# A change to a kernel

A Trainium2 kernel in raw Bass. Each change is traced through the code before it is run; then its result is given, and at the end why.

## The inputs

From the reference program:

~~~python
kernel_name = 'mk_metaformer_d4_conv_nchw256_r4_5ba5d0'
~~~

The reference program's inputs, by name, type and shape:

~~~text
x: float32 [8, 64, 16, 16]
L0_conv_qkv_w: float32 [192, 64, 1, 1]
L0_conv_qkv_b: float32 [192]
L0_conv_dw3_w: float32 [192, 1, 3, 3]
L0_conv_dw3_b: float32 [192]
L0_conv_pw3_w: float32 [192, 24, 1, 1]
L0_conv_pw3_b: float32 [192]
L0_conv_dw5_w: float32 [192, 1, 5, 5]
L0_conv_dw5_b: float32 [192]
L0_conv_pw5_w: float32 [192, 24, 1, 1]
L0_conv_pw5_b: float32 [192]
L0_conv_proj_w: float32 [64, 192, 1, 1]
L0_conv_proj_b: float32 [64]
L0_ffn_gate_w: float32 [64, 8]
L0_ffn_gate_b: float32 [8]
L0_ffn_W1: float32 [8, 64, 128]
L0_ffn_b1: float32 [8, 128]
L0_ffn_W2: float32 [8, 128, 64]
L0_ffn_b2: float32 [8, 64]
L1_conv_w1: float32 [64, 64, 3, 3]
L1_conv_b1: float32 [64]
L1_conv_w2: float32 [72, 64, 3, 3]
L1_conv_b2: float32 [72]
L1_conv_wd: float32 [64, 64, 3, 3]
L1_ffn_attention_mask: float32 [8, 1, 1, 1024]
L1_ffn_wr: float32 [64, 1]
L1_ffn_br: float32 [1]
L1_ffn_w1: float32 [64, 256]
L1_ffn_b1: float32 [256]
L1_ffn_w2: float32 [256, 64]
L1_ffn_b2: float32 [64]
L2_conv_weight: float32 [256, 64]
L2_conv_bias: float32 [256]
L2_ffn_Wr: float32 [64, 8]
L2_ffn_br: float32 [8]
L2_ffn_W1: float32 [8, 64, 64]
L2_ffn_b1: float32 [8, 64]
L2_ffn_g1: float32 [8, 64]
L2_ffn_be1: float32 [8, 64]
L2_ffn_m1: float32 [8, 64]
L2_ffn_v1: float32 [8, 64]
L2_ffn_W2: float32 [8, 64, 64]
L2_ffn_b2: float32 [8, 64]
L2_ffn_g2: float32 [8, 64]
L2_ffn_be2: float32 [8, 64]
L2_ffn_m2: float32 [8, 64]
L2_ffn_v2: float32 [8, 64]
L2_ffn_Wo: float32 [8, 64, 64]
L2_ffn_bo: float32 [8, 64]
L3_conv_w_in: float32 [64, 1, 3, 3]
L3_conv_b_in: float32 [64]
L3_conv_w_red: float32 [16, 64]
L3_conv_b_red: float32 [16]
L3_conv_w_span: float32 [9, 16]
L3_conv_b_span: float32 [9]
L3_conv_w_out: float32 [64, 1, 3, 3]
L3_conv_b_out: float32 [64]
L3_ffn_gate_w: float32 [64, 8]
L3_ffn_gate_b: float32 [8]
L3_ffn_w1: float32 [8, 64, 256]
L3_ffn_b1: float32 [8, 256]
L3_ffn_w2: float32 [8, 256, 64]
L3_ffn_b2: float32 [8, 64]
~~~

## The kernel

This version passes the check below. Parts that the changes do not touch are left out, as marked.

~~~python
from contextlib import ExitStack
import concourse.bass as bass
import numpy as np
from concourse import mybir
ALU = mybir.AluOpType
ACT = mybir.ActivationFunctionType
F32 = mybir.dt.float32
BF16 = mybir.dt.bfloat16
FP16 = mybir.dt.float16
I32 = mybir.dt.int32
AX = mybir.AxisListType
P = 128
B, C, H, W = 8, 64, 16, 16
NB = B // 2
PIX = H * W
COLS = NB * PIX
HC = COLS // 2
TILES = B * PIX // P
PITCH, PW = H + 2, W + 4
PROWS = 2 + NB * PITCH
AROWS = (NB - 1) * PITCH + H
E = 8
HD = 8
SCALES = 3
SAMPLES = 36
CG = 16
FH0, FH1, FH3 = 128, 256, 256
CAP = -(-5 * B * PIX // (4 * E))
TOPK = PIX // 2 - 1
GSCALE = 4096.0
BIG = 1.0e30
SECTIONS = [
    [("center", P), ("mean32", 32), ("spread", 4 * P), ("ident", P), ("ones", P), ("before", E * E), ("epsc", 1), ("epst", 1), ("epsa", 1), ("epsb", 1)],
    [("wq3", 3 * P), ("bq3", 3), ("wkv", 2 * P), ("bkv", SCALES * 2 * P), ("dw5", 75), ("db5", 3), ("dw3", 27), ("db3", 3),
     ("pwq", 6 * P), ("bqq", 3), ("pwkv", 12 * P), ("proj", 3 * P), ("bproj", 1), ("vkmask", P), ("headmask", 32), ("headspread", 4 * P)],
    [("gate0", 2 * E), ("gb0", E), ("w1_0", E * 2 * FH0), ("b1_0", E), ("w2_0", E * C), ("b2_0", C),
     ("sel24", E)],
    [("c1w", 9 * P), ("c1b", 1), ("c2w", 9 * 144), ("c2b", 72), ("pos", 2 * 72),
     ("qidx", 2), ("wd", 5 * C)],
    [("wr1", 2), ("br1", 1), ("before1", 2 * PIX), ("w1_1", 2 * FH1), ("b1_1", 2), ("w2_1", 2 * C), ("b2_1", 1)],
    [("ssw", 4 * P), ("ssb", 4)],
    [("wr2", E), ("br2", E), ("w1_2", E * P), ("w2_2", E * P), ("wo_2", E * P), ("bn1", 5 * E),
     ("bn2", 5 * E), ("bo2", P)],
    [("dwi", 9), ("dbi", 1), ("red", 32), ("bred", 1), ("span", 9 * P), ("dwo", 9), ("dbo", 1)],
    [("gate3", 2 * E), ("gb3", E), ("tri", P), ("w1_3", E * FH3), ("b1_3", E * 2), ("w2_3", E * 2 * C), ("b2_3", C)],
]
AT = {}
WIDTH = []
for _n, _s in enumerate(SECTIONS):
    _at = 0
    for _name, _cols in _s:
# ... lines 52 to 58 stand in the diff
        def sem(name):
            return ctx.enter_context(nc.semaphore(name))
        X = sb("X", [P, COLS])
        Y = sb("Y", [P, COLS])
        SQ = sb("SQ", [P, COLS])
        SD = sb("SD", [P, COLS])
        wconst = sb("wconst", [P, WIDTH[0]])
        wbuf = [sb(f"wbuf{i}", [P, max(w for n, w in enumerate(WIDTH) if n and n % 2 == i)]) for i in range(2)]
        wsb = [wconst if n == 0 else wbuf[n % 2] for n in range(len(SECTIONS))]
        PS = ctx.enter_context(nc.psum_tensor("PS", [P, 8 * 512], F32))
        def bank(n, cols=512):
            return PS[:, n * 512:n * 512 + cols]
        def wt(name, a=0, n=None, p0=0, p1=P):
            s, at, cols = AT[name]
            n = cols - a if n is None else n
            return wsb[s][p0:p1, at + a:at + a + n]
        x_in = sem("x_in")
        w_in = [sem(f"w_in{n}") for n in range(len(SECTIONS))]
        stored = sem("stored")
        ln_centered, ln_squared, ln_var, ln_sd, ln_rstd, ln_spread, ln_placed, ln_done = (sem(n) for n in (
            "ln_centered", "ln_squared", "ln_var", "ln_sd", "ln_rstd", "ln_spread", "ln_placed", "ln_done"))
        dve_step = sem("dve_step")
        act_step = sem("act_step")
        pool_step = sem("pool_step")
        steps = {"dve": 0, "act": 0, "pool": 0}
        def load_weights(sp, n):
            sp.dma_start(wsb[n][:, 0:WIDTH[n]], packs[n]).then_inc(w_in[n], 16)
        def after(eng, ins):
            steps["dve"] += 1
            ins.then_inc(dve_step, 1)
            eng.wait_ge(dve_step, steps["dve"])
        def after_act(eng, ins):
            steps["act"] += 1
            ins.then_inc(act_step, 1)
            eng.wait_ge(act_step, steps["act"])
        def after_pool(eng, ins):
            steps["pool"] += 1
            ins.then_inc(pool_step, 1)
            eng.wait_ge(pool_step, steps["pool"])
        def ln_pe(pe, n):
# ... lines 99 to 106 left out
            for h in range(2):
                pe.wait_ge(ln_rstd, 2 * n + h + 1)
                for q in range(4):
                    mm = pe.matmul(bank(2 + h)[:, q * P:(q + 1) * P], wt("spread", q * P, P), SD[:, h * P:(h + 1) * P],
# ... lines 111 to 153 left out
        with ExitStack() as sctx, nc.Block() as block:
            QKVP = [sb(f"QKVP{j}", [P, PROWS, PW], F32, sctx) for j in range(3)]
# ... lines 156 to 161 left out
            KSUM = sb("KSUM", [P, SCALES, NB, 32], F32, sctx)
# ... lines 163 to 166 left out
            padded, diag, ones_set, qkv_in, kv_ps, kv_biased, kv_ready, dw3_ps, d3_ready, d5_ready = (sem(n) for n in (
                "padded", "diag", "ones_set", "qkv_in", "kv_ps", "kv_biased", "kv_ready", "dw3_ps", "d3_ready", "d5_ready"))
            qkv_ps, q_ps, q_ready, vk_ps, vk_ready, den_ps, den_out, den_inv, num_ps, num_out, inv_ps, att_ready, proj_ps = (
                sem(n) for n in ("qkv_ps", "q_ps", "q_ready", "vk_ps", "vk_ready", "den_ps", "den_out", "den_inv", "num_ps",
                                 "num_out", "inv_ps", "att_ready", "proj_ps"))
            tap_ready, tap_used, d5a_ready = sem("tap_ready"), sem("tap_used"), sem("d5a_ready")
# ... lines 173 to 175 left out
            def _(sp):
                xv = x_dram.rearrange("(g b) c p -> g c b p", g=2)
                for g in range(2):
                    sp.dma_start(X[C * g:C * g + C, :].rearrange("c (b p) -> c b p", b=NB), xv[g]).then_inc(x_in, 16)
                for n in range(3):
                    load_weights(sp, n)
            @block.gpsimd
            def _(pool):
# ... lines 184 to 188 left out
                for m in range(27):
                    pool.tensor_scalar(DG[:, m, :], wt("ident"), wt("dw3", m, 1), None, ALU.mult).then_inc(diag, 1)
# ... lines 191 to 211 left out
            def _(pe):
# ... lines 213 to 223 left out
                def kv_group(s, g):
# ... lines 225 to 227 left out
                    for i in range(2):
# ... lines 229 to 233 left out
                        else:
                            for j in range(3):
                                r0 = g * PITCH + i * (H // 2)
                                src = D3[j][:, cc] if s == 1 else D5[j][:, r0:r0 + H // 2, :].rearrange("p r w -> p (r w)")
                                mm = pe.matmul(o, src, wt("pwkv", ((s - 1) * 3 + j) * 2 * P, 2 * P),
# ... lines 239 to 281 left out
                def queries(s):
                    for h in range(2):
                        if s == 2:
                            pe.wait_ge(q_ready, 3 + h)
                        for j in range(3):
                            src = D3[j][:, h * HC:(h + 1) * HC] if s == 1 else acc_images(D5[j], h)
                            mm = pe.matmul(bank(4 + h), wt("pwq", ((s - 1) * 3 + j) * P, P), src,
# ... lines 289 to 324 left out
            def _(act):
# ... lines 326 to 330 left out
                for j in range(3):
                    for h in range(2):
                        act.wait_ge(qkv_ps, 2 * j + h + 1)
                        src = bank(qbank[2 * j + h])
                        if j == 0:
                            act.activation(QR[0][:, h * HC:(h + 1) * HC], src, ACT.Relu, bias=wt("bqq", 0, 1)).then_inc(q_ready, 1)
                        act.activation(pair(QKVP[j], h, 2, 2), images(src), ACT.Identity, bias=wt("bq3", j, 1)).then_inc(qkv_in, 1)
                for j in range(3):
                    act.wait_ge(qkv_in, 2 * j + 2)
                    for i in range(GTAPS):
                        m = VTAPS + i
                        src = QKVP[j][:, m // 5:m // 5 + AROWS, m % 5:m % 5 + W]
                        if i == 0:
                            if j >= 2:
                                act.wait_ge(d5_ready, j - 1)
                            act.activation(D5B[j % 2][:, :, :], src, ACT.Identity, bias=wt("db5", j, 1), scale=wt("dw5", j * 25 + m, 1)).then_inc(tap_ready, 1)
# ... lines 347 to 350 left out
                        act.activation(TAP[n % 2][:, :, :], src, ACT.Copy, scale=wt("dw5", j * 25 + m, 1)).then_inc(tap_ready, 1)
# ... lines 352 to 364 left out
                def numerators(s):
                    for bp in range(2):
                        n = 2 * s + bp
                        act.wait_ge(num_ps, n + 1)
                        act.activation(ATT[s][:, bp * HC:(bp + 1) * HC], bank(2), ACT.Copy).then_inc(num_out, 1)
# ... lines 370 to 378 left out
            def _(dve):
# ... lines 380 to 382 left out
                def kv_bias(s):
                    for g in range(NB):
                        n = 4 * s + g
                        dve.wait_ge(kv_ps, n + 1)
                        bias = wt("bkv", s * 2 * P, 2 * P).rearrange("p (o c) -> p o c", o=1).broadcast_to([P, 2, 2 * P])
                        dve.tensor_tensor(KV[:, s, g, :, 0:2 * P], bank(n % 2).rearrange("p (t c) -> p t c", t=2), bias,
                                          ALU.add).then_inc(kv_biased, 1)
                def mask_vk(s):
                    for bp in range(2):
                        n = 2 * s + bp
                        dve.wait_ge(vk_ps, n + 1)
                        for i in range(2):
                            ps = bank(6 + n % 2)[:, i * 129:(i + 1) * 129]
                            dve.tensor_tensor(VK[:, s, 2 * bp + i, :], ps[:, 0:P], wt("vkmask"), ALU.mult)
                            ins = dve.tensor_scalar(KSUM[:, s, 2 * bp + i, :], wt("headmask"), ps[:, P:P + 1], None, ALU.mult)
                        ins.then_inc(vk_ready, 1)
# ... lines 399 to 408 left out
                def depthwise5(j):
                    for m in range(VTAPS):
                        src = QKVP[j][:, m // 5:m // 5 + AROWS, m % 5:m % 5 + W]
                        w = wt("dw5", j * 25 + m, 1)
                        if m == 0:
                            after(dve, dve.tensor_scalar(D5[j][:, :, :], src, w, None, ALU.mult))
                        else:
                            ins = dve.scalar_tensor_tensor(out=D5[j][:, :, :], in0=src, scalar=w, in1=D5[j][:, :, :],
                                                           op0=ALU.mult, op1=ALU.add)
                            if m < VTAPS - 1:
                                after(dve, ins)
                            else:
                                ins.then_inc(d5a_ready, 1)
# ... lines 422 to 441 left out
        def softmax_dve(dve, LG, RED, n, exps, k, summed):
            mx = RED[:, 0:n].rearrange("p (t o) -> p t o", o=1)
            after(dve, dve.tensor_reduce(RED[:, 0:n], LG[:, :, :], AX.X, ALU.max))
            dve.tensor_tensor(LG[:, :, :], LG[:, :, :], mx.broadcast_to([P, n, E]), ALU.subtract).then_inc(exps, 1)
# ... lines 446 to 448 left out
            after(dve, dve.tensor_tensor(LG[:, :, :], LG[:, :, :], mx.broadcast_to([P, n, E]), ALU.mult))
        def rank_dve(dve, PR, CMP, CMP2, RANK):
            shape = [P, TILES, E, E]
            ej = PR[:, :, :].rearrange("p t (o j) -> p t o j", o=1).broadcast_to(shape)
            ee = PR[:, :, :].rearrange("p t (e o) -> p t e o", o=1).broadcast_to(shape)
            low = wt("before").rearrange("p (o e j) -> p o e j", o=1, e=E).broadcast_to(shape)
            dve.tensor_tensor(CMP[:, :, :, :], ej, ee, ALU.is_gt)
            after(dve, dve.tensor_tensor(CMP2[:, :, :, :], ej, ee, ALU.is_equal))
# ... lines 457 to 459 left out
        with ExitStack() as sctx, nc.Block() as block:
            LG = sb("LG", [P, TILES, E], F32, sctx)
# ... lines 462 to 472 left out
            g_ps, g_exp, g_sum, cw_ready, cwt_ps, cwt_in, hid_ps, hid_in, bc_ps, hs_ready, hs_used, f0_ps, cast0, cwt3_ps = (
                sem(n) for n in ("g_ps", "g_exp", "g_sum", "cw_ready", "cwt_ps", "cwt_in", "hid_ps", "hid_in",
                                 "bc_ps", "hs_ready", "hs_used", "f0_ps", "cast0", "cwt3_ps"))
            CH = 4
            zeroed = sem("zeroed")
            @block.sync
            def _(sp):
                load_weights(sp, 3)
# ... lines 481 to 485 left out
            def _(pe):
# ... lines 487 to 493 left out
                for q in range(4):
                    for i in range(4):
                        t = 4 * q + i
                        mm = pe.transpose(bank(q)[0:E, i * P:(i + 1) * P], LG[:, t, :], wt("ident"))
# ... lines 498 to 534 left out
            def _(act):
# ... lines 536 to 540 left out
                for q in range(4):
                    act.wait_ge(cwt_ps, q + 1)
                    act.activation(CWT[0:E, q * HC:(q + 1) * HC], bank(q)[0:E, :], ACT.Copy).then_inc(cwt_in, 1)
                for q in range(2):
                    act.wait_ge(cwt3_ps, q + 1)
                    act.activation(CWT3[0:3 * E, q * 1024:(q + 1) * 1024], bank(4 + q).bitcast(BF16)[0:3 * E, :], ACT.Copy).then_inc(cwt_in, 1)
# ... lines 547 to 552 left out
            def _(dve):
                ln_dve(dve, 1, flat)
                dve.wait_ge(w_in[2], 16)
                sel = wt("sel24").rearrange("p (e o) -> p e o", o=1).broadcast_to([P, E, P])
                dve.tensor_copy(SELB[:, :].rearrange("p (e m) -> p e m", e=E), sel).then_inc(cast0, 1)
                dve.tensor_copy(IDB[:, :], wt("ident"))
                dve.wait_ge(g_ps, 1)
                for bh in range(2):
                    gb = wt("gb0").rearrange("p (o e) -> p o e", o=1).broadcast_to([P, 8, E])
                    raw = bank(4, TILES * E).rearrange("p (r h e) -> p h r e", h=2, e=E)
                    ins = dve.tensor_tensor(LG[:, 8 * bh:8 * bh + 8, :], raw[:, bh], gb, ALU.add)
                after(dve, ins)
                softmax_dve(dve, LG, RED, TILES, g_exp, 1, g_sum)
                rank_dve(dve, LG, CMP, CMP2, RANK)
                after(dve, dve.tensor_scalar(RANK[:, :, :], RANK[:, :, :], 2.0, None, ALU.is_lt))
                dve.tensor_tensor(LG[:, :, :], LG[:, :, :], RANK[:, :, :], ALU.mult).then_inc(cw_ready, 1)
                dve.wait_ge(cw_ready, 1)
                after(dve, dve.tensor_copy(CW3[:, :, 0, :], LG[:, :, :]))
                after(dve, dve.tensor_tensor(RANK[:, :, :], LG[:, :, :], CW3[:, :, 0, :], ALU.subtract))
                after(dve, dve.tensor_copy(CW3[:, :, 1, :], RANK[:, :, :]))
                after(dve, dve.tensor_tensor(RANK[:, :, :], RANK[:, :, :], CW3[:, :, 1, :], ALU.subtract))
                dve.tensor_copy(CW3[:, :, 2, :], RANK[:, :, :]).then_inc(cast0, 1)
                for n in range(E * CH):
                    dve.wait_ge(hid_in, n + 1)
                    dve.wait_ge(bc_ps, n + 1)
                    if n >= 4:
                        dve.wait_ge(hs_used, n - 3)
                    dve.tensor_tensor(HS[:, n % 4, :], bank(5 + n % 3), HID[:, n % 2, :], ALU.mult).then_inc(hs_ready, 1)
                for bp in range(2):
                    c = slice(bp * HC, (bp + 1) * HC)
                    dve.wait_ge(f0_ps, bp + 1)
                    dve.tensor_tensor(X[:, c], bank(bp), X[:, c], ALU.add)
        with ExitStack() as sctx, nc.Block() as block:
            VTA = sb("VTA", [P, 5, TILES * P], F32, sctx)
            front = VTA[:, :, :].rearrange("p n c -> p (n c)")
            YP = front[:, 0:PROWS * PW].rearrange("p (r w) -> p r w", w=PW)
            shifted = [front[:, PROWS * (PW + k * W):PROWS * (PW + (k + 1) * W)].rearrange("p (r w) -> p r w", w=W) for k in range(5)]
            XS, HS3 = shifted[0:2], shifted[2:5]
            GX = sb("GX", [P, 2, 2, NB, 4, P], FP16, sctx)
            PY = sb("PY", [P, TILES, 72], F32, sctx)
            BASE = sb("BASE", [P, TILES, 72], F32, sctx)
            U0 = sb("U0", [P, TILES, 72], F32, sctx)
            U1 = sb("U1", [P, TILES, 72], F32, sctx)
            WC = sb("WC", [P, SAMPLES, TILES, 4], F32, sctx)
# ... lines 597 to 616 stand in the diff
            def _(pool):
                pool.memset(YP[:, :, :], 0.0).then_inc(y_pad, 1)
                for k in range(3):
                    pool.memset(HS3[k][:, :, :], 0.0).then_inc(h_pad, 1)
                for s in range(SAMPLES):
                    pool.wait_ge(u_ready, s + 1)
                    after_pool(pool, pool.tensor_tensor(V1[:, :, :, :], U[s % 2][:, :, 0:2, :], U[s % 2][:, :, 2:4, :], ALU.add))
                    if s >= 16 and s % 8 == 0:
                        pool.wait_ge(vt_ps, 4 * (s // 8 - 1))
                    pool.tensor_tensor(VAL[:, (s // 8) % 2, :, s % 8, :], V1[:, :, 0, :], V1[:, :, 1, :], ALU.add).then_inc(val_ready, 1)
                    steps["pool"] += 0
                    pool.wait_ge(val_ready, s + 1)
            @block.tensor
            def _(pe):
                ln_pe(pe, 2)
                pe.wait_ge(w_in[3], 16)
                for h in range(2):
                    pe.wait_ge(ln_done, 5 + h)
                    for m in range(9):
                        mm = pe.matmul(bank(4 + h), wt("c1w", m * P, P), pair(YP, h, 1 + m // 3, 1 + m % 3),
                                       start=(m == 0), stop=(m == 8))
                    mm.then_inc(c1_ps, 1)
                pe.wait_ge(xs_ready, 2)
                for n in range(2 * NB):
                    bl, qh = n // 2, n % 2
                    if n >= 4:
                        pe.wait_ge(gx_done, n - 3)
                    for k in range(4):
                        r0 = bl * PITCH + 2 + qh * (H // 2) + k // 2
                        src = XS[k % 2][:, r0:r0 + H // 2, :].rearrange("p r w -> p (r w)")
                        mm = pe.transpose(bank(n % 4)[:, k * P:(k + 1) * P], src, wt("ident"))
                    mm.then_inc(gx_ps, 1)
                pe.wait_ge(h_in, 6)
                pe.wait_ge(gx_done, 2 * NB)
                for g in range(NB):
                    for i in range(2):
                        for m in range(9):
                            r0 = g * PITCH + i * (H // 2) + 1 + m // 3
                            src = HS3[m % 3][:, r0:r0 + H // 2, :].rearrange("p r w -> p (r w)")
                            mm = pe.matmul(bank(g)[:, i * 144:(i + 1) * 144], src, wt("c2w", m * 144, 144),
                                           start=(m == 0), stop=(m == 8))
                    mm.then_inc(c2_ps, 1)
                pe.wait_ge(idx_ready, 1)
                for q in range(2):
# ... lines 661 to 676 stand in the diff
                    for half in range(2):
                        if s >= 2:
                            pe.wait_ge(u_ready, s - 1)
                        for i in range(8):
                            t = 8 * half + i
                            o = bank(4 + 2 * (s % 2) + half)[:, i * 64:(i + 1) * 64]
                            for qh in range(2):
                                for part in range(2):
                                    src = GX[:, part, qh, i // 2, :, half * C + g * CG:half * C + (g + 1) * CG]
                                    mm = pe.matmul(o, OH[:, s % 2, qh, t * P:(t + 1) * P], src,
                                                   start=(qh == 0 and part == 0), stop=(qh == 1 and part == 1))
                    mm.then_inc(ga_ps, 1)
                def contract(ch):
                    ns = min(8, SAMPLES - 8 * ch)
                    rows = ns * CG
# ... lines 692 to 721 stand in the diff
                act.wait_ge(w_in[3], 16)
                act.wait_ge(h_pad, 3)
                for h in range(2):
                    act.wait_ge(c1_ps, h + 1)
                    for k in range(3):
                        a, b = max(0, 1 - k), min(W, W + 1 - k)
                        act.activation(pair(HS3[k], h, 2, 0)[:, :, :, a:b], images(bank(4 + h))[:, :, :, a + k - 1:b + k - 1],
                                       ACT.Identity, bias=wt("c1b")).then_inc(h_in, 1)
                for n in range(2 * NB):
                    bl, qh = n // 2, n % 2
                    act.wait_ge(gx_ps, n + 1)
                    act.activation(GX[:, 0, qh, bl, :, :], bank(n % 4).rearrange("p (k c) -> p k c", k=4), ACT.Copy,
                                   scale=GSCALE).then_inc(gx_hi, 1)
# ... lines 735 to 759 stand in the diff
                ln_dve(dve, 2, padded_y)
                dve.wait_ge(w_in[3], 16)
# ... lines 762 to 770 stand in the diff
                    dve.scalar_tensor_tensor(out=GX[:, 1, qh, bl, :, :].rearrange("p k c -> p (k c)"), in0=bank(n % 4), scalar=GSCALE,
                                             in1=GX[:, 0, qh, bl, :, :].rearrange("p k c -> p (k c)"), op0=ALU.mult,
                                             op1=ALU.subtract).then_inc(gx_done, 1)
                bias = wt("c2b").rearrange("p (o q k) -> p o q k", o=1, q=1).broadcast_to([P, 2, 2, 72])
                for g in range(NB):
                    dve.wait_ge(c2_ps, g + 1)
                    o = PY[:, :, :].rearrange("p (h r) k -> p h r k", h=2)[:, :, 2 * g:2 * g + 2, :]
                    ins = dve.tensor_tensor(o, bank(g, 288).rearrange("p (r h k) -> p h r k", r=2, h=2), bias, ALU.add)
                after(dve, ins)
                pos = wt("pos").rearrange("p (o h k) -> p o h k", o=1, h=2).broadcast_to([P, B, 2, 72])
                pyv = PY[:, :, :].rearrange("p (b h) k -> p b h k", h=2)
                after(dve, dve.tensor_tensor(pyv, pyv, pos, ALU.add))
                after(dve, dve.tensor_scalar(BASE[:, :, :], PY[:, :, :], -0.5, 0.0, ALU.add, ALU.max))
                after(dve, dve.tensor_scalar(BASE[:, :, :], BASE[:, :, :], float(H - 2), 8388608.0, ALU.min, ALU.add))
                after(dve, dve.tensor_scalar(BASE[:, :, :], BASE[:, :, :], -8388608.0, None, ALU.add))
                after(dve, dve.scalar_tensor_tensor(out=IDX[:, :, :], in0=BASE[:, :, 0:36], scalar=float(W), in1=BASE[:, :, 36:72],
                                                    op0=ALU.mult, op1=ALU.add))
                dve.tensor_tensor(PY[:, :, :], PY[:, :, :], BASE[:, :, :], ALU.subtract).then_inc(idx_ready, 1)
                dve.wait_ge(idx_ready, 1)
                dve.tensor_scalar(U0[:, :, :], PY[:, :, :], -1.0, 1.0, ALU.mult, ALU.add)
                after(dve, dve.tensor_scalar(U1[:, :, :], PY[:, :, :], -1.0, 2.0, ALU.mult, ALU.add))
                dve.scalar_tensor_tensor(out=U0[:, :, :], in0=PY[:, :, :], scalar=1.0, in1=U0[:, :, :], op0=ALU.add, op1=ALU.min)
                after(dve, dve.scalar_tensor_tensor(out=U1[:, :, :], in0=PY[:, :, :], scalar=0.0, in1=U1[:, :, :],
                                                    op0=ALU.add, op1=ALU.min))
                dve.tensor_scalar(U0[:, :, :], U0[:, :, :], 0.0, None, ALU.max)
                after(dve, dve.tensor_scalar(U1[:, :, :], U1[:, :, :], 0.0, None, ALU.max))
                for k in range(4):
                    wy = (U0, U1)[k // 2][:, :, 0:36].rearrange("p t s -> p s t")
                    wx = (U0, U1)[k % 2][:, :, 36:72].rearrange("p t s -> p s t")
# ... lines 800 to 810 stand in the diff
                    if s >= 2:
                        dve.wait_ge(val_ready, s - 1)
                    for half in range(2):
                        o = U[s % 2][:, 8 * half:8 * half + 8, :, :].rearrange("p t k c -> p (t k) c")
                        src = bank(4 + 2 * (s % 2) + half).rearrange("p (k c) -> p k c", c=CG)
                        w = WC[:, s, 8 * half:8 * half + 8, :].rearrange("p t (k o) -> p (t k) o", o=1).broadcast_to([P, 32, CG])
                        ins = dve.tensor_tensor(o, src, w, ALU.mult)
                    ins.then_inc(u_ready, 1)
                compare(0)
                for s in range(SAMPLES):
                    if s + 1 < SAMPLES:
                        compare(s + 1)
# ... lines 823 to 829 stand in the diff
            WSEL = sb("WSEL", [P, TILES], F32, sctx)
            CNT = sb("CNT", [P, 2, TILES], F32, sctx)
            JUNK = sb("JUNK", [P, 2, TILES, PIX], F32, sctx)
            DIAG = sb("DIAG", [P, TILES, P], F32, sctx)
            DIAG2 = sb("DIAG2", [P, TILES, P], F32, sctx)
            WMB = sb("WMB", [P, COLS], F32, sctx)
            HID = sb("HID1", [P, 4, HC], F32, sctx)
            w_ps, dg_ready, row_ps, dg2_ready, wm_ps, wm_in, hid_ps, hid_in, hid_used, f_ps = (sem("s4_" + n) for n in (
                "w_ps", "dg_ready", "row_ps", "dg2_ready", "wm_ps", "wm_in", "hid_ps", "hid_in", "hid_used", "f_ps"))
            UNITS = [(bh, bp, m) for bp in range(2) for m in range(2) for bh in range(2)]
            @block.sync
            def _(sp):
                load_weights(sp, 5)
            @block.tensor
            def _(pe):
                ln_pe(pe, 3)
                pe.wait_ge(w_in[4], 16)
                for r in range(TILES // 2):
                    pe.wait_ge(ln_done, 7 + r // NB)
                    mm = pe.matmul(bank(4)[:, r * 2:(r + 1) * 2], Y[:, r * P:(r + 1) * P], wt("wr1"), start=True, stop=True)
                mm.then_inc(w_ps, 1)
                for q in range(4):
                    pe.wait_ge(dg_ready, q + 1)
                    pe.matmul(bank(q), wt("ones"), DIAG[:, 4 * q:4 * q + 4, :], start=True, stop=True).then_inc(row_ps, 1)
                pe.wait_ge(dg2_ready, 1)
                for bp in range(2):
                    for bh in range(2):
                        q = 2 * bh + bp
                        mm = pe.matmul(bank(6 + bp)[C * bh:C * bh + C, :], wt("ones", 0, C), DIAG2[:, 4 * q:4 * q + 4, :],
                                       start=True, stop=True)
# ... lines 860 to 878 left out
            def _(act):
                ln_act(act, 3, "epst")
                act.wait_ge(w_in[4], 16)
                for bp in range(2):
                    act.wait_ge(wm_ps, bp + 1)
                    act.activation(WMB[:, bp * HC:(bp + 1) * HC], bank(6 + bp), ACT.Copy).then_inc(wm_in, 1)
# ... lines 885 to 890 left out
            def _(dve):
# ... lines 892 to 894 left out
                for bh in range(2):
                    raw = bank(4, TILES).rearrange("p (r h) -> p h r", h=2)
                    ins = dve.tensor_scalar(WCOL[:, 8 * bh:8 * bh + 8], raw[:, bh], wt("br1"), None, ALU.add)
                after(dve, ins)
                for t in range(TILES):
                    ins = dve.tensor_scalar(DIAG[:, t, :], wt("ident"), WCOL[:, t:t + 1], None, ALU.mult)
                    if t % 4 == 3:
                        ins.then_inc(dg_ready, 1)
                for t in range(TILES):
# ... lines 904 to 906 left out
                    ins = dve.scalar_tensor_tensor(out=JUNK[:, 1, t, :], in0=row, scalar=WCOL[:, t:t + 1],
                                                   in1=wt("before1", (t % 2) * PIX, PIX), op0=ALU.is_equal, op1=ALU.mult,
                                                   accum_out=CNT[:, 1, t:t + 1])
                after(dve, ins)
# ... lines 911 to 913 left out
                for t in range(TILES):
                    ins = dve.tensor_scalar(DIAG2[:, t, :], wt("ident"), WSEL[:, t:t + 1], None, ALU.mult)
                ins.then_inc(dg2_ready, 1)
# ... lines 917 to 924 left out
        with ExitStack() as sctx, nc.Block() as block:
            GATES = [sb(f"GATE{k}", [P, COLS], F32, sctx) for k in range(4)]
            ST = sb("ST", [P, COLS], F32, sctx)
            gate_ps, gate_in = sem("s5_gate_ps"), sem("s5_gate_in")
            gbank = [4, 5, 6, 7, 0, 1, 2, 3]
            @block.sync
            def _(sp):
                load_weights(sp, 6)
# ... lines 933 to 965 left out
        with ExitStack() as sctx, nc.Block() as block:
            SUM = sb("SUM", [P, PIX], F32, sctx)
            LG = sb("LG2", [P, 2, E], F32, sctx)
# ... lines 969 to 973 left out
            BNT = [sb(f"BNT{i}", [P, E], F32, sctx) for i in range(2)]
# ... lines 975 to 977 left out
            (bn_sd, bn_done, sum_done, g_ps, g_exp, g_sum, g_ready, wt_ps, wt_in, wb_ps, wb_in, a_ps, a_in, b_ps, b_in, weighted,
             c_done, f_ps) = (sem("s6_" + n) for n in (
# ... lines 980 to 983 left out
            def _(sp):
                load_weights(sp, 7)
            @block.tensor
            def _(pe):
# ... lines 988 to 994 left out
                for h in range(2):
                    mm = pe.transpose(bank(5)[0:E, h * P:(h + 1) * P], LG[:, h, :], wt("ident"))
# ... lines 997 to 1024 left out
                for h in range(2):
                    rhs = WT[:, :].rearrange("p (o n) -> p o n", o=1).broadcast_to([E, 2, PIX])
                    pe.matmul(bank(h), wt("bo2", 0, P, 0, E), rhs, start=False, stop=True).then_inc(f_ps, 1)
            @block.scalar
            def _(act):
# ... lines 1030 to 1036 left out
                act.activation(WT[:, :], bank(5)[0:E, 0:PIX], ACT.Copy).then_inc(wt_in, 1)
                for q in range(4):
                    act.wait_ge(wb_ps, q + 1)
                    act.activation(WB[:, 2 * q:2 * q + 2, :], bank(4 + q).rearrange("p (e n) -> p e n", e=2), ACT.Copy).then_inc(wb_in, 1)
# ... lines 1041 to 1059 left out
            def _(dve):
# ... lines 1061 to 1064 left out
                dve.tensor_copy(SEL2[:, :, :], wt("ident", 0, E, 0, E).rearrange("p (e o) -> p e o", o=1).broadcast_to([E, E, P]))
                dve.wait_ge(bn_sd, 2)
                for i in range(2):
# ... lines 1068 to 1072 left out
                    ins = dve.tensor_tensor(BNT[i][:, :], BNT[i][:, :], wt(name, 2 * E, E), ALU.add)
                ins.then_inc(bn_done, 1)
                dve.wait_ge(g_ps, 1)
                br = wt("br2").rearrange("p (o e) -> p o e", o=1).broadcast_to([P, 2, E])
# ... lines 1077 to 1081 left out
                for n in range(NU):
# ... lines 1083 to 1085 left out
                    w = WB[:, n // 2, :].rearrange("p (o n) -> p o n", o=1).broadcast_to([P, 2, PIX])
# ... lines 1087 to 1092 left out
        with ExitStack() as sctx, nc.Block() as block:
# ... lines 1094 to 1098 left out
            y_pad, pads, diag, ones_set, z_ps, z_in, r_ps, r_in, k_ps, k_used, o_ready, o_ps = (sem("s7_" + n) for n in (
                "y_pad", "pads", "diag", "ones_set", "z_ps", "z_in", "r_ps", "r_in", "k_ps", "k_used", "o_ready", "o_ps"))
# ... lines 1101 to 1103 left out
            def _(sp):
                load_weights(sp, 8)
            @block.gpsimd
            def _(pool):
                pool.memset(YP[:, :, :], 0.0).then_inc(y_pad, 1)
# ... lines 1109 to 1111 left out
                for i, name in enumerate(("dwi", "dwo")):
                    for m in range(9):
                        pool.tensor_scalar(DGI[:, 9 * i + m, :], wt("ident"), wt(name, m, 1), None, ALU.mult).then_inc(diag, 1)
# ... lines 1115 to 1152 left out
            def _(dve):
                dve.memset(R[32:33, :], 1.0).then_inc(ones_set, 1)
                dve.wait_ge(y_pad, 1)
# ... lines 1156 to 1174 left out
        with ExitStack() as sctx, nc.Block() as block:
            LG = sb("LG8", [P, TILES, E], F32, sctx)
# ... lines 1177 to 1181 left out
            TOT = sb("TOT", [P, 3, TILES, E], F32, sctx)
            GATE = sb("GATE8", [P, 2, TILES], F32, sctx)
            DIAG = sb("DIAG8", [P, TILES, P], F32, sctx)
# ... lines 1185 to 1190 left out
            (g_ps, g_exp, g_sum, oh_ready, cum_ps, nm_ready, t_ps, t_in, yu_in, scale_ready, sc_ps, sc_in, hid_ps, hid_in_a, hid_in_v,
             hid_used, f_ps) = (sem("s8_" + n) for n in (
                "g_ps", "g_exp", "g_sum", "oh_ready", "cum_ps", "nm_ready", "t_ps", "t_in", "yu_in", "scale_ready", "sc_ps", "sc_in",
# ... lines 1194 to 1196 left out
            zeroed = sem("s8_zeroed")
# ... lines 1198 to 1202 left out
            def _(pe):
# ... lines 1204 to 1209 left out
                pe.wait_ge(oh_ready, 1)
# ... lines 1211 to 1213 left out
                for k in range(2):
# ... lines 1215 to 1217 left out
                    for q in range(4):
                        for i in range(4):
                            mm = pe.transpose(bank(q)[0:E, i * P:(i + 1) * P], (OH8, RANK)[k][:, 4 * q + i, :], wt("ident"))
# ... lines 1221 to 1253 left out
            def _(act):
# ... lines 1255 to 1258 left out
                for bh in range(2):
                    act.activation(YU[0:C, bh * COLS:(bh + 1) * COLS], Y[C * bh:C * bh + C, :], ACT.Copy).then_inc(yu_in, 1)
                act.wait_ge(g_exp, 1)
                act.activation(LG[:, :, :], LG[:, :, :], ACT.Exp).then_inc(g_sum, 1)
                for k in range(2):
                    for q in range(4):
                        act.wait_ge(t_ps, 4 * k + q + 1)
                        o = OHT[0:E, q * HC:(q + 1) * HC] if k == 0 else YU[C:C + E, q * HC:(q + 1) * HC]
                        act.activation(o, bank(q)[0:E, :], ACT.Copy).then_inc(t_in, 1)
# ... lines 1268 to 1273 left out
                for bp in range(2):
                    act.wait_ge(sc_ps, bp + 1)
                    act.activation(SCB[:, bp * HC:(bp + 1) * HC], bank(6 + bp), ACT.Copy).then_inc(sc_in, 1)
            @block.vector
            def _(dve):
# ... lines 1279 to 1281 left out
                for bh in range(2):
                    gb = wt("gb3").rearrange("p (o e) -> p o e", o=1).broadcast_to([P, 8, E])
                    raw = bank(4, TILES * E).rearrange("p (r h e) -> p h r e", h=2, e=E)
                    ins = dve.tensor_tensor(LG[:, 8 * bh:8 * bh + 8, :], raw[:, bh], gb, ALU.add)
                after(dve, ins)
                softmax_dve(dve, LG, RED, TILES, g_exp, 1, g_sum)
                rank_dve(dve, LG, CMP, CMP2, RANK)
                dve.tensor_scalar(OH8[:, :, :], RANK[:, :, :], 1.0, None, ALU.is_lt).then_inc(oh_ready, 1)
                dve.wait_ge(oh_ready, 1)
# ... lines 1291 to 1295 left out
                for i, d in enumerate((1, 2, 4, 8)):
                    src, dst = TOT[:, i % 2], TOT[:, (i + 1) % 2]
                    dve.tensor_copy(dst[:, 0:d, :], src[:, 0:d, :])
                    after(dve, dve.tensor_tensor(dst[:, d:TILES, :], src[:, d:TILES, :], src[:, 0:TILES - d, :], ALU.add))
# ... lines 1300 to 1305 left out
                for t in range(TILES):
                    ins = dve.tensor_scalar(DIAG[:, t, :], wt("ident"), GATE[:, 0, t:t + 1], None, ALU.mult)
                ins.then_inc(scale_ready, 1)
# ... lines 1309 to 1316 left out
                for bp in range(2):
# ... lines 1318 to 1322 left out
                    after(dve, dve.tensor_tensor(MASK[:, :], FIN[:, 0, :], FIN[:, 0, :], ALU.is_equal))
# ... lines 1324 to 1329 left out
        with nc.Block() as block:
            @block.sync
            def _(sp):
                ov = out_dram.rearrange("(g b) c p -> g c b p", g=2)
                for g in range(2):
                    sp.dma_start(ov[g], X[C * g:C * g + C, :].rearrange("c (b p) -> c b p", b=NB)).then_inc(stored, 16)
                sp.wait_ge(stored, 32)
def pack_weights(v):
    packs = [np.zeros((P, w), np.float32) for w in WIDTH]
    def put(name, a, p0=0, at=0):
# ... lines 1340 to 1343 left out
        packs[s][p0:p0 + a.shape[0], c0 + at:c0 + at + a.shape[1]] = a
# ... lines 1345 to 1352 left out
    def rows(name, a, at=0):
        put(name, np.broadcast_to(np.asarray(a).reshape(1, -1), (P, np.asarray(a).size)), 0, at)
# ... lines 1355 to 1357 left out
    put("ident", eye)
    put("center", eye - blocks / C)
    put("mean32", np.kron(np.eye(2, dtype=f), np.full((C, 16), 1.0 / C, f)))
    for q in range(4):
        for bh in range(2):
            put("spread", np.ones((1, C), f), 32 * q + 16 * bh, q * P + C * bh)
# ... lines 1364 to 1367 left out
    ch = [np.array([g * 24 + j * HD + e for g in range(8) for e in range(HD)]) for j in range(3)]
    qkv_w = v["L0_conv_qkv_w"][:, :, 0, 0]
    for j in range(3):
        diag2("wq3", qkv_w[ch[j]].T, j * P)
        twice("bq3", v["L0_conv_qkv_b"][ch[j]][:, None], j)
        for k in ("3", "5"):
            w = v[f"L0_conv_dw{k}_w"][ch[j], 0]
            twice("dw" + k, w.reshape(C, -1), j * w.shape[1] * w.shape[2])
            twice("db" + k, v[f"L0_conv_dw{k}_b"][ch[j]][:, None], j)
    for i in range(2):
        diag2("wkv", qkv_w[ch[1 + i]].T, i * P)
    for s, (w, b) in enumerate((("qkv_w", "qkv_b"), ("pw3_w", "pw3_b"), ("pw5_w", "pw5_b"))):
        b = v["L0_conv_" + b]
        rows("bkv", np.concatenate([b[ch[1]], b[ch[1]], b[ch[2]], b[ch[2]]]), s * 2 * P)
        twice("bqq", b[ch[0]][:, None], s)
# ... lines 1383 to 1403 left out
    rows("gb0", v["L0_ffn_gate_b"])
    rows("before", np.tril(np.ones((E, E), f), -1))
# ... lines 1406 to 1413 left out
    order = np.array([(s * 2 + xy) for xy in range(2) for s in range(SAMPLES)])
# ... lines 1415 to 1418 left out
    rows("c2b", v["L1_conv_b2"][order])
    pix = np.arange(P)
    tap = np.arange(SAMPLES) % 9
    for h in range(2):
        py = (pix // W + h * H // 2)[:, None] + (tap // 3 - 1)[None]
        px = (pix % W)[:, None] + (tap % 3 - 1)[None]
        put("pos", np.concatenate([py, px], 1).astype(f), 0, h * 72)
        put("qidx", (pix + h * P)[:, None].astype(f), 0, h)
    wd = v["L1_conv_wd"].reshape(C, 4, CG, 9).transpose(1, 3, 2, 0).reshape(SAMPLES * CG, C)
# ... lines 1428 to 1430 left out
    rows("br1", v["L1_ffn_br"])
# ... lines 1432 to 1443 left out
    rows("br2", v["L2_ffn_br"])
# ... lines 1445 to 1454 left out
    diag2("red", v["L3_conv_w_red"].T, 0)
    put("bred", v["L3_conv_b_red"][:, None], 0)
    put("bred", v["L3_conv_b_red"][:, None], 16)
    for k in range(9):
        a = np.broadcast_to(v["L3_conv_w_span"][k][:, None], (16, C))
        put("span", a, 0, k * P)
        put("span", a, 16, k * P + C)
        put("span", np.broadcast_to(v["L3_conv_b_span"][k:k + 1, None], (1, P)), 32, k * P)
    twice("dwo", v["L3_conv_w_out"].reshape(C, 9))
    twice("dbo", v["L3_conv_b_out"][:, None])
    diag2("gate3", v["L3_ffn_gate_w"])
    rows("gb3", v["L3_ffn_gate_b"])
    put("tri", np.triu(np.ones((P, P), f)))
    put("w1_3", v["L3_ffn_w1"].transpose(1, 0, 2))
    for e in range(E):
        put("w1_3", np.full((1, FH3), -BIG, f), C + e, e * FH3)
        for m in range(2):
            put("b1_3", v["L3_ffn_b1"][e, m * P:(m + 1) * P, None], 0, 2 * e + m)
            put("w2_3", v["L3_ffn_w2"][e, m * P:(m + 1) * P], 0, (2 * e + m) * C)
    put("b2_3", v["L3_ffn_b2"])
    return packs
def kernel(**inputs):
    import concourse.bacc as bacc
    from concourse.bass_utils import run_bass_kernel_spmd
    v = {k: np.asarray(a) for k, a in inputs.items()}
    nc = bacc.Bacc("TRN2", target_bir_lowering=False, num_devices=1)
    arrays = {"x_dram": np.ascontiguousarray(v["x"]).reshape(B, C, PIX)}
    x_dram = nc.dram_tensor("x_dram", (B, C, PIX), F32, kind="ExternalInput").ap()
    packs = []
    for n, a in enumerate(pack_weights(v)):
# ... lines 1485 to 1490 stand in the diff
~~~

## The check

Each version is built for the chip and then run in the instruction-level simulator with its race detector on. The run must end, and the outputs must be finite and agree with the reference within bounds. A version can fail by a data race, a semaphore race, a deadlock, NaN or inf, wrong values, a read of memory that it has not written, or a refusal by the build. The simulator fills memory that was never written with NaN and refuses most reads of bytes that still belong to an earlier tile. The race detector takes semaphore waits and drains, with what follows from them, as order. Queue order serves between TensorE's matmuls and transposes, except in the row-tile case below; on another engine it does not order a compute instruction's write after an earlier compute instruction's read, whatever the distance. It also counts as data races, when nothing orders them, two engines on one PSUM bank and 32-partition quadrant, reads included; two matmuls from different row tiles of one tiling mode into one bank and quadrant; and two Pool instructions in which different Q7 cores both read or both write the same 16 partitions, the cores being counted from each operand's start partition. A wait on an engine's compute instruction covers its earlier compute instructions. Most reads of SBUF or PSUM bytes last written under another tensor's name are refused, padding included.

## Change 1, to the kernel above

~~~diff
--- before.py
+++ after.py
@@ -52,7 +52,7 @@
         AT[_name] = (_n, _at, _cols)
         _at += _cols
     WIDTH.append(_at)
-def build(nc, x_dram, packs, out_dram):
+def build(nc, x_dram, packs, idx_dram, out_dram):
     with ExitStack() as ctx:
         def sb(name, shape, dt=F32, where=None):
             return (where or ctx).enter_context(nc.sbuf_tensor(name, shape, dt))
@@ -597,20 +597,28 @@
             IDX = sb("IDX", [P, TILES, SAMPLES], FP16, sctx)
             IDXT = sb("IDXT", [SAMPLES, TILES * P], FP16, sctx)
             IDH = sb("IDH", [P, P], FP16, sctx)
-            SELH = sb("SELH", [SAMPLES, SAMPLES * P], FP16, sctx)
-            BC = sb("BC", [P, 2, 2048], FP16, sctx)
+            NBC = 4
+            BC = sb("BC", [P, NBC, TILES * P], FP16, sctx)
             OH = sb("OH", [P, 2, 2, 2048], FP16, sctx)
             U = [a[:, :].rearrange("p (t k c) -> p t k c", t=TILES, k=4) for a in (SQ, SD)]
             V1 = sb("V1", [P, TILES, 2, CG], F32, sctx)
             VAL = sb("VAL", [P, 2, TILES, 8, CG], F32, sctx)
-            (y_pad, c1_ps, h_in, h_pad, c2_ps, gx_ps, gx_hi, gx_done, idx_ready, cast1, idxt_ps, idxt_in, bcx_ps, bcx_in,
+            (y_pad, c1_ps, h_in, h_pad, c2_ps, gx_ps, gx_hi, gx_done, idx_ready, cast1, idxt_ps, idxt_in, idx_out,
              oh_ready, oh_used, ga_ps, u_ready, u_used, val_ready, vt_ps, vt_in, dc_ps, xs_ready) = (
                 sem("s3_" + n) for n in ("y_pad", "c1_ps", "h_in", "h_pad", "c2_ps", "gx_ps", "gx_hi", "gx_done", "idx_ready",
-                "cast1", "idxt_ps", "idxt_in", "bcx_ps", "bcx_in", "oh_ready", "oh_used", "ga_ps", "u_ready", "u_used",
+                "cast1", "idxt_ps", "idxt_in", "idx_out", "oh_ready", "oh_used", "ga_ps", "u_ready", "u_used",
                 "val_ready", "vt_ps", "vt_in", "dc_ps", "xs_ready"))
+            bc_in = [sem(f"bc_in{i}") for i in range(NBC)]
             @block.sync
             def _(sp):
                 load_weights(sp, 4)
+                sp.wait_ge(idxt_in, 2)
+                sp.dma_start(idx_dram, IDXT[:, :]).then_inc(idx_out, 16)
+                sp.wait_ge(idx_out, 16)
+                for s in range(SAMPLES):
+                    if s >= NBC:
+                        sp.wait_ge(oh_ready, s - NBC + 1)
+                    sp.dma_start(BC[:, s % NBC, :], idx_dram[s:s + 1, :].broadcast_to([P, TILES * P])).then_inc(bc_in[s % NBC], 16)
             def padded_y(h):
                 return pair(YP, h, 2, 2), images
             @block.gpsimd
@@ -661,16 +669,6 @@
                     for i in range(8):
                         mm = pe.transpose(bank(6 + q).bitcast(FP16)[0:SAMPLES, i * P:(i + 1) * P], IDX[:, 8 * q + i, :], IDH[:, :])
                     mm.then_inc(idxt_ps, 1)
-                pe.wait_ge(idxt_in, 2)
-                def spread(s):
-                    for q in range(2):
-                        n = 2 * s + q
-                        if n >= 1:
-                            pe.wait_ge(bcx_in, n)
-                        for i in range(2):
-                            c = (2 * q + i) * 512
-                            mm = pe.matmul(bank(2 + i), SELH[:, s * P:(s + 1) * P], IDXT[:, c:c + 512], start=True, stop=True)
-                        mm.then_inc(bcx_ps, 1)
                 def gather(s):
                     g = s // 9
                     pe.wait_ge(oh_ready, s + 1)
@@ -692,30 +690,30 @@
                     pe.wait_ge(val_ready, 8 * ch + ns)
                     for q in range(4):
                         n = 4 * ch + q
-                        if n >= 1:
-                            pe.wait_ge(vt_in, n)
+                        if n >= 2:
+                            pe.wait_ge(vt_in, n - 1)
                         for i in range(4):
                             src = VAL[:, ch % 2, 4 * q + i, 0:ns, :].rearrange("p s c -> p (s c)")
-                            mm = pe.transpose(bank(1)[0:rows, i * P:(i + 1) * P], src, wt("ident"))
+                            mm = pe.transpose(bank(q % 2)[0:rows, i * P:(i + 1) * P], src, wt("ident"))
                         mm.then_inc(vt_ps, 1)
                     return rows
-                spread(0)
-                for s in range(SAMPLES):
-                    if s + 1 < SAMPLES:
-                        spread(s + 1)
-                    gather(s)
-                    if s >= 9 and s % 8 == 1:
-                        contract(s // 8 - 1)
-                contract(4)
-                pe.wait_ge(vt_in, 20)
-                for bp in range(2):
-                    for ch in range(5):
-                        rows = P if ch < 4 else 64
+                def project(ch):
+                    rows = P if ch < 4 else 64
+                    pe.wait_ge(vt_in, 4 * ch + 4)
+                    for bp in range(2):
                         for bh in range(2):
                             mm = pe.matmul(bank(2 + bp)[C * bh:C * bh + C, :], wt("wd", ch * C, C, 0, rows),
                                            VTA[0:rows, ch, (2 * bh + bp) * HC:(2 * bh + bp + 1) * HC],
                                            start=(ch == 0), stop=(ch == 4))
-                    mm.then_inc(dc_ps, 1)
+                        mm.then_inc(dc_ps, 1)
+                for s in range(SAMPLES):
+                    gather(s)
+                    if s >= 9 and s % 8 == 1:
+                        contract(s // 8 - 1)
+                    if s >= 12 and s % 8 == 4:
+                        project(s // 8 - 1)
+                contract(4)
+                project(4)
             @block.scalar
             def _(act):
                 ln_act(act, 2, "epsc")
@@ -735,25 +733,13 @@
                 for q in range(2):
                     act.wait_ge(idxt_ps, q + 1)
                     act.activation(IDXT[:, q * 1024:(q + 1) * 1024], bank(6 + q).bitcast(FP16)[0:SAMPLES, :], ACT.Copy).then_inc(idxt_in, 1)
-                def spread(s):
-                    for q in range(2):
-                        n = 2 * s + q
-                        act.wait_ge(bcx_ps, n + 1)
-                        if s >= 2:
-                            act.wait_ge(oh_ready, s - 1)
-                        act.activation(BC[:, s % 2, q * 1024:(q + 1) * 1024], PS[:, 1024:2048], ACT.Copy).then_inc(bcx_in, 1)
                 def evac(ch):
                     rows = P if ch < 4 else 64
                     for q in range(4):
                         act.wait_ge(vt_ps, 4 * ch + q + 1)
-                        act.activation(VTA[0:rows, ch, q * 512:(q + 1) * 512], bank(1)[0:rows, :], ACT.Copy).then_inc(vt_in, 1)
-                spread(0)
-                for s in range(SAMPLES):
-                    if s + 1 < SAMPLES:
-                        spread(s + 1)
-                    if s >= 9 and s % 8 == 1:
-                        evac(s // 8 - 1)
-                evac(4)
+                        act.activation(VTA[0:rows, ch, q * 512:(q + 1) * 512], bank(q % 2)[0:rows, :], ACT.Copy).then_inc(vt_in, 1)
+                for ch in range(5):
+                    evac(ch)
             @block.vector
             def _(dve):
                 dve.wait_ge(y_pad, 1)
@@ -762,9 +748,7 @@
                 dve.wait_ge(ln_done, 6)
                 for k in range(2):
                     dve.tensor_copy(XS[k][:, :, :], YP[:, :, 2 + k:2 + k + W]).then_inc(xs_ready, 1)
-                dve.tensor_copy(IDH[:, :], wt("ident"))
-                sel = wt("ident", 0, SAMPLES, 0, SAMPLES).rearrange("p (s o) -> p s o", o=1).broadcast_to([SAMPLES, SAMPLES, P])
-                dve.tensor_copy(SELH[:, :].rearrange("p (s m) -> p s m", s=SAMPLES), sel).then_inc(cast1, 1)
+                dve.tensor_copy(IDH[:, :], wt("ident")).then_inc(cast1, 1)
                 for n in range(2 * NB):
                     bl, qh = n // 2, n % 2
                     dve.wait_ge(gx_hi, n + 1)
@@ -800,11 +784,11 @@
                     ins = dve.scalar_tensor_tensor(out=WC[:, :, :, k], in0=wy, scalar=1.0 / GSCALE, in1=wx, op0=ALU.mult, op1=ALU.mult)
                 after(dve, ins)
                 def compare(s):
-                    dve.wait_ge(bcx_in, 2 * s + 2)
+                    dve.wait_ge(bc_in[s % NBC], 16 * (s // NBC + 1))
                     if s >= 2:
                         dve.wait_ge(ga_ps, s - 1)
                     for qh in range(2):
-                        ins = dve.tensor_scalar(OH[:, s % 2, qh, :], BC[:, s % 2, :], wt("qidx", qh, 1), None, ALU.is_equal)
+                        ins = dve.tensor_scalar(OH[:, s % 2, qh, :], BC[:, s % NBC, :], wt("qidx", qh, 1), None, ALU.is_equal)
                     ins.then_inc(oh_ready, 1)
                 def weigh(s):
                     dve.wait_ge(ga_ps, s + 1)
@@ -823,7 +807,7 @@
                     weigh(s)
                 for bp in range(2):
                     c = slice(bp * HC, (bp + 1) * HC)
-                    dve.wait_ge(dc_ps, bp + 1)
+                    dve.wait_ge(dc_ps, 8 + bp + 1)
                     dve.scalar_tensor_tensor(out=X[:, c], in0=bank(2 + bp), scalar=0.0, in1=X[:, c], op0=ALU.max, op1=ALU.add)
         with ExitStack() as sctx, nc.Block() as block:
             WCOL = sb("WCOL", [P, TILES], F32, sctx)
@@ -1485,6 +1469,7 @@
         arrays[f"pack{n}_dram"] = a
         packs.append(nc.dram_tensor(f"pack{n}_dram", a.shape, F32, kind="ExternalInput").ap())
     out = nc.dram_tensor("out_dram", (B, C, PIX), F32, kind="ExternalOutput").ap()
-    build(nc, x_dram, packs, out)
+    idx_dram = nc.dram_tensor("idx_dram", (SAMPLES, TILES * P), FP16, kind="Internal").ap()
+    build(nc, x_dram, packs, idx_dram, out)
     r = run_bass_kernel_spmd(nc, [arrays], core_ids=[0])
     return r.results[0]["out_dram"].reshape(B, C, H, W)
~~~

### Trace

1. The diff, hunk by hunk.
 - `build` takes `idx_dram`.
 - `SELH` goes; `BC` becomes `[P, NBC, TILES * P]` with `NBC = 4`. `bcx_ps` and `bcx_in` go; `idx_out` and four `bc_in` semaphores come.
 - The sync queue stores `IDXT` to `idx_dram` and loads `BC` by a broadcast DMA for each sample.
 - PE loses `spread` and its `idxt_in` wait.
 - `contract` alternates banks 0 and 1. `project(ch)` replaces the final contraction, on banks 2 and 3, and touches `dc_ps`.
 - ACT loses `spread`; `evac` reads `bank(q % 2)` and runs for five chunks in a row.
 - DVE: `cast1` moves to the `IDH` copy, `compare` waits on `bc_in`, and the last wait becomes `dc_ps >= 8 + bp + 1`.
 - `kernel` makes `idx_dram`, (36, 2048) FP16, internal.

2. Space and operands. `TILES` is 8*256/128 = 16, so a row is 2048 elements. `BC` grows from 8192 to 16384 bytes per partition, while `SELH` frees 36*128*2 = 9216, so the total falls. Both DMAs move FP16 to FP16 from the sync queue, so there is no cast; the Trainium skill ties casting and accumulating DMAs to GpSimd. The broadcast repeats a source, not a destination, which the skill's DMA page permits. Closed.

3. Is `idx_dram` written before it is read? `sp.wait_ge(idxt_in, 2)` follows both ACT copies into `IDXT[0:36]`. The store increments `idx_out` by 16, and `sp.wait_ge(idx_out, 16)` stands before the first load. The skill's DMA page says that queue order does not order two DMAs but that the full completion count does. Here the full count is awaited, so the read is ordered.

4. `BC` slots. Samples 0 to 3 load slots 0 to 3 with no wait. Sample 4 waits `oh_ready >= 1`, which is `compare(0)` finished reading slot 0. Sample 35 uses slot 3 and waits `oh_ready >= 32`, which is `compare(31)`, the previous user of slot 3. `compare(35)` waits `bc_in[3] >= 16*9 = 144`, and slot 3 is loaded for s = 3, 7, ..., 35, nine loads. Could two loads in flight share a semaphore? The load of s is issued only after `compare(s - 4)`, which waited for the full count of that slot. Closed.

5. PE no longer waits `idxt_in >= 2`. Banks 6 and 7 hold the index transposes until ACT reads them, and `gather(1)` writes those banks. `gather` starts with `pe.wait_ge(oh_ready, s + 1)`. That increment follows `compare(s)`, then `bc_in`, then the sync queue's wait on `idxt_in >= 2`. The order survives by that chain.

6. `contract` and `evac`. Number n = 4*ch + q uses bank q % 2, so the previous user is n - 2, finished when `vt_in >= n - 1`. The code waits exactly that for n >= 2: n = 2 waits 1, n = 16 waits 15, n = 19 waits 18. For n = 0 and 1, banks 0 and 1 were last read by DVE for the c2 results, and `idx_ready` comes after those reads. ACT waits `vt_ps >= 4*ch + q + 1` before reading. Closed.

7. Do `VTA` writes destroy live data, since `front` views the same tensor? `evac(0)` starts after `contract(0)`, which is issued after the c2 matmuls that read `HS3` and after the `XS` transposes. The views belong to the one tensor `VTA`, and each chunk's rows are written before they are projected. Closed.

8. Does `project` accumulate safely over time? The first matmul in bank 2 + bp has `start=(ch == 0)`; `bh` 0 and 1 are partitions 0-63 and 64-127, different quadrants. The skill's PSUM page clears written-bits only in the quadrants written, so neither group clears the other. Between chunks, gathers use banks 4-7 and transposes banks 0 and 1, so banks 2 and 3 are left alone. `pe.wait_ge(vt_in, 4 * ch + 4)` orders the `VTA` reads. At ch = 4, K is 64 rows starting at row 0, so there is no shift to another row position. Closed.

9. Which chunks are projected? The loop is `for s in range(SAMPLES)` with 36, so s = 0 to 35.
 - Contracts, `s >= 9 and s % 8 == 1`: s = 9, 17, 25, 33 give chunks 0, 1, 2, 3; `contract(4)` follows. All five run.
 - Projects, `s >= 12 and s % 8 == 4`: s = 12, 20, 28 give chunks 0, 1, 2. The next would be s = 36, outside the loop. After it come `contract(4)` and `project(4)`.
 - So `project(3)` is never called.

10. What does that do to `dc_ps`? `mm.then_inc(dc_ps, 1)` stands within `for bp in range(2)`, after the `bh` loop: two increments a call. Four calls give 2 + 2 + 2 + 2 = 8. The first DVE wait after the samples is `dve.wait_ge(dc_ps, 8 + bp + 1)`, that is 9, then 10. Those constants fit five projections. No other printed line increments `dc_ps`, so the value stops at 8.

11. Could anything stop PE earlier? At s = 9 `contract(0)` waits `val_ready >= 8`, from gathers 0-7 already issued. At s = 12 `project(0)` waits `vt_in >= 4`, which ACT reaches from `vt_ps` alone. Pool at s = 16 waits `vt_ps >= 4`, from `contract(0)` at s = 9. At s = 35 nothing new is waited for. `contract(4)` waits `val_ready >= 36`, and all samples flow. PE finishes its stream.

12. Neighbours and counts. `cast1` is still incremented once, now on the `IDH` copy itself; PE's wait on it is in a left-out line. The named semaphores net +3, and those visible sum to about 150, against the 256 on the core, of which some are reserved. No refusal follows from these.

13. Weighing. The broadcast path, slot reuse and bank alternation are ordered. One fault remains, certain on every schedule: chunk 3 is never projected, so `dc_ps` ends at 8 while DVE waits for 9 in the final add to `X`. DVE never leaves the block. The missing chunk would also make the sums wrong, but the wait comes before any use of them. The forecast is a hang.

Verdict before the run: it deadlocks (chance of passing: 2 in 100).

### Result

The version deadlocked.

~~~text
DeadlockException: Deadlock detected!
simulate(): machine quiescent with 7 timeline(s) still parked — deadlock:
  Core 0: DVE is stuck at I-4778 (TensorScalarPtr, kernel.py:811): s3_dc_ps (Sem184) is 8 and must be >= 9. Everything found on this core that adds to it has run; PE I-4339 (Matmult, kernel.py:705) is the last in program order.
  Core 0: ACT is stuck at I-4787 (EventSemaphore, just before kernel.py:116): barrier_Pool_Activation_PE_DVE_SP_release (Sem97) is 0 and must be >= 1. PL I-4796 (EventSemaphore) would add 4, but comes 1 instruction after I-4795, where PL is stuck; 6 more instructions would add to it.
  Core 0: PL is stuck at I-4795 (EventSemaphore, just after kernel.py:634): barrier_Pool_Activation_PE_DVE_SP_gather (Sem96) is 3 and must be >= 4. DVE I-4790 (Drain, just before kernel.py:124) would add 1, but comes 3 instructions after I-4778, where DVE is stuck; 24 more instructions would add to it.
  Core 0: SP is stuck at I-4793 (EventSemaphore, just before kernel.py:85): barrier_Pool_Activation_PE_DVE_SP_release (Sem97) is 0 and must be >= 1. PL I-4796 (EventSemaphore) would add 4, but comes 1 instruction after I-4795, where PL is stuck; 6 more instructions would add to it.
  Core 0: PE is stuck at I-4789 (EventSemaphore, just before kernel.py:100): barrier_Pool_Activation_PE_DVE_SP_release (Sem97) is 0 and must be >= 1. PL I-4796 (EventSemaphore) would add 4, but comes 1 instruction after I-4795, where PL is stuck; 6 more instructions would add to it.
~~~

## Trying a fix

Steps 9 and 10 found it. The first message line is theirs: DVE at I-4778 needs `s3_dc_ps` at 9, but PE leaves it at 8. The ACT, PL, SP and PE lines show only the closing barrier. The repair must supply `project(3)` before `project(4)`.

~~~diff
--- before.py
+++ after.py
@@ -713,4 +713,5 @@
                     if s >= 12 and s % 8 == 4:
                         project(s // 8 - 1)
+                project(3)
                 contract(4)
                 project(4)
~~~

Five calls of `project` give ten increments, so the waits for 9 and 10 are met after the closing matmuls of banks 2 and 3, and every chunk enters the sum. `project(3)` waits `vt_in >= 16`, which ACT reaches from `contract(3)` at s = 33 without needing `contract(4)`. No space or semaphore is added. A race hidden behind the deadlock is the remaining risk, but slots, banks and `VAL` halves all look ordered. Chance of passing: 90 in 100.

The patched version passed the check.

The run confirms that the added `project(3)` cures the fault: the waits for 9 and 10 are met, and the outputs agree with the reference, chunk 3 included. The patched version was not run on a chip. The patch keeps the whole change. It orders slightly more than the transposes need: PE now waits `vt_in >= 16` before the first transposes of `contract(4)`, where `vt_in >= 15` would have served. No other printed place needs the same mend.

## Why change 1 failed

The rule is arithmetic in the code: a wait for a count needs that many increments, and the sum needs every chunk. Before the change, `for ch in range(5)` ran all five chunks before each increment, and DVE waited for `bp + 1`. A chip would be harmed too: DVE would wait on a semaphore that no remaining instruction raises (not run). The Trainium skill's page on debugging hangs lists unsatisfiable semaphore waits as a cause of hangs.

The trace in hindsight. Steps 9 and 10 decided it, and both hold.

One clause of step 12 is false: it puts PE's wait on `cast1` in a left-out line. This block's own PE lines are all printed, in the kernel or in the diff, and none of them waits on `cast1`; only parts of the shared helper `ln_pe`, called at the start, are left out. PE's reads of `IDH` are ordered by `pe.wait_ge(idx_ready, 1)`, since DVE raises `idx_ready` after the `IDH` copy.

The patched version, which differs by one line, settles under the check the doubts closed in steps 2 to 8: the store and broadcast through `idx_dram`, the slot waits, the alternating banks, and the accumulation in banks 2 and 3. It does not settle them for a chip. Step 12's total of about 150 semaphores counts the visible declarations alone; the build shows only that the whole number fits.

To carry over. When a final contraction is spread over a loop under a modulo condition, list the trips on which each chunk is handled, tail included, and compare the total of increments with the constant in the last wait.
